# A change to a kernel

A Trainium2 kernel in raw Bass. Each change is traced through the code before it is run; then its result is given, and at the end why.

## The inputs

The reference program's inputs, by name, type and shape:

~~~text
x: float32 [1024, 128]
src: int32 [32768]
dst: int32 [32768]
edge_attr_64: float32 [32768, 64]
L0_gnn_mW1: float32 [320, 256]
L0_gnn_mb1: float32 [256]
L0_gnn_mW2: float32 [256, 256]
L0_gnn_mb2: float32 [256]
L0_gnn_mW3: float32 [256, 128]
L0_gnn_mb3: float32 [128]
L0_gnn_uW1: float32 [384, 256]
L0_gnn_ub1: float32 [256]
L0_gnn_uW2: float32 [256, 256]
L0_gnn_ub2: float32 [256]
L0_gnn_uW3: float32 [256, 128]
L0_gnn_ub3: float32 [128]
L1_gnn_W: float32 [128, 128]
L1_gnn_b: float32 [128]
~~~

## The kernel

This version passes the check below. Parts that the changes do not touch are left out, as marked.

~~~python
from contextlib import ExitStack
import concourse.bass as bass
from concourse import mybir
P = 128
ALU = mybir.AluOpType
ACT = mybir.ActivationFunctionType
F32 = mybir.dt.float32
F32R = mybir.dt.float32r
BF16 = mybir.dt.bfloat16
F16 = mybir.dt.float16
I32 = mybir.dt.int32
AX_X = mybir.AxisListType.X
LN_EPS = 1e-5
def gnn_preln_kernel(nc, x, src_cols, dst_cols, edge_attr_t, mW1, mb1, mW2, mb2_cols, mW3, mb3,
                     uW1, ub1_cols, uW2, ub2_cols, uW3, ub3, gcn_W, gcn_b, out):
    N, D = x.shape
    TILES = src_cols.shape[1]
    ED = edge_attr_t.shape[0]
    H = mW2.shape[0]
    NC = N // P
    KH = H // P
    GT = 4
    GE = GT * P
    GROUPS = TILES // GT
    HB = 512
    NH = N // HB
    HC = NC // NH
    halves_by_m = [(n, m) for n in range(NH) for m in range(KH)]
    VT = 10
    NW = 32
    WD = N // NW
    WK = WD * NC
    KR, KN, KP = 3, 86, 88
    MORE = NW * TILES
    WARM = 12
    PAD = 2 * VT
    HOT = 2
    PAIR_ATT = 32
    DR, DN, DP = 3, 342, 344
    IN_ROWS = (0, 2)
    assert D == P and 2 * ED == P and H == 2 * P and GROUPS % 2 == 0
    table_a = nc.dram_tensor("table_a", [N, H], F32).ap()
    table_b = nc.dram_tensor("table_b", [N, H], F32).ap()
    with ExitStack() as ctx:
        def sb(name, shape, dt=F32):
            return ctx.enter_context(nc.sbuf_tensor(name, shape, dt))
        def sem(name):
            return ctx.enter_context(nc.semaphore(name))
        bank = [ctx.enter_context(nc.psum_tensor(f"bank{i}", [P, HB], F32)) for i in range(8)]
# ... lines 50 to 54 left out
        u1_bank = [bank[2:4], bank[4:6]]
        u2_bank = [bank[6:8], bank[0:2]]
        u3_bank = bank[2:4]
        h2t_bank = bank[4:6]
        xw_bank = bank[6:8]
        agg_bank = bank[0:4]
        x_sb = sb("x_sb", [P, NC, D])
        ends_i = sb("ends_i", [P, 2, TILES], I32)
        src_i, dst_i = ends_i[:, 0, :], ends_i[:, 1, :]
# ... lines 64 to 76 left out
        gw_sb = sb("gw_sb", [P, D])
        gb_all = sb("gb_all", [P, D])
        iota_h = sb("iota_h", [P, DR * DN], F16)
        ident = sb("ident", [P, P])
        ones_col = sb("ones_col", [P, 1])
        w2_hi = sb("w2_hi", [P, KH, H], F32R)
# ... lines 83 to 87 left out
        mv = sb("mv", [P, NC, 2])
        root = sb("root", [P, 2, NC])
        inv_root = sb("inv_root", [P, 2, NC])
        rstd, dinv = inv_root[:, 0, :], inv_root[:, 1, :]
        h_sb = sb("h_sb", [P, NC, D])
# ... lines 93 to 113 left out
        rows_i = sb("rows_i", [1, 2 * NW], I32)
# ... lines 115 to 122 left out
        ct_sb = sb("ct_sb", [P, NC, N])
# ... lines 124 to 128 left out
        deg_in = sb("deg_in", [P, NC])
        cnt = sb("cnt", [P, NC])
        cb3 = sb("cb3", [P, NC, D])
        e_raw = sb("e_raw", [P, 2, GE])
        h1_hi = sb("h1_hi", [P, 2, KH, GE], F32R)
        h1_lo = sb("h1_lo", [P, 2, KH, GE], F32R)
        h2_sb = sb("h2_sb", [P, KH, GE])
        m_hi = sb("m_hi", [P, 2, GT, D], F32R)
        m_lo = sb("m_lo", [P, 2, GT, D], F32R)
        inc = sb("inc", [P, GT, DR * DN], F32R)
        dist = sb("dist", [P, GT, DR * DP], F16)
        h_hi, h_lo = inc[:, 2, 0:N], inc[:, 3, 0:N]
        w1_hi, w1_lo = inc[:, 1, 0:2 * H], inc[:, 1, 2 * H:4 * H]
        iota_f = ct_sb[:, 0, :]
        xb_sb = x_sb
        h_t = cb3[:, :, :].rearrange("p c d -> p (c d)")
        tab_all = tab_sb[:, :, :, :].rearrange("p c t n -> p (c t n)")
        got = tab_all.rearrange("p (b t s n) -> p b t s n", b=2, t=GT, s=2)
        u_a = tab_all[:, 0:KH * N].rearrange("p (k n) -> p k n", k=KH)
        sum_t = tab_all[:, KH * N:KH * N + N]
        x1_sb = tab_all[:, KH * N + N:KH * N + 2 * N].rearrange("p (c d) -> p c d", c=NC)
        tail_sb = oh_key[:, :, :, :, :].rearrange("p h t r n -> p (h t r n)").bitcast(F32)
        y_sb = tail_sb[:, 0:N].rearrange("p (c d) -> p c d", c=NC)
        o_sb = tail_sb[:, N:2 * N].rearrange("p (c d) -> p c d", c=NC)
        ld_x = [sem("ld_x0"), sem("ld_x1")]
        ld_idx = sem("ld_idx")
        ld_w1 = sem("ld_w1")
# ... lines 156 to 163 left out
        h_ready = sem("h_ready")
# ... lines 165 to 194 left out
        into_ready = sem("into_ready")
# ... lines 196 to 205 left out
        z2_psum = sem("z2_psum")
# ... lines 207 to 215 left out
        u1_added = sem("u1_added")
# ... lines 217 to 221 left out
        var2_ready = sem("var2_ready")
        std2_ready = sem("std2_ready")
        h2n_ready = sem("h2n_ready")
        h2t_psum = sem("h2t_psum")
        h2t_ready = sem("h2t_ready")
        xw_psum = sem("xw_psum")
        y_ready = sem("y_ready")
        agg_psum = sem("agg_psum")
        pre_ready = sem("pre_ready")
        gelu_ready = sem("gelu_ready")
        out_ready = sem("out_ready")
        stored = sem("stored")
        block = ctx.enter_context(nc.Block())
        def exists(g):
            return not isinstance(g, int) or 0 <= g < GROUPS
        def wait(engine, semaphore, value):
            if not isinstance(value, int) or value > 0:
                engine.wait_ge(semaphore, value)
        LAST_W = 2 * (NW - 1)
        def made_in(i):
            return 0 <= i and i + 1 < NW
        def summed_in(b, i):
            return b == 0 and 0 <= i < NW
        FIRST = -2
        def is_first(g):
            return isinstance(g, int) and g == 0
        def run_groups(engine, group, start, after=None):
            for g in range(start, GROUPS + 1):
                group(g, g % 2, g // 2)
                if after and g in after:
                    after[g]()
        @block.sync
        def _(sp):
            for n in range(NH):
                sp.dma_start(x_sb[:, n * HC:(n + 1) * HC, :],
                             x[n * HB:(n + 1) * HB, :].rearrange("(c p) d -> p c d", p=P)).then_inc(ld_x[n], 16)
            sp.dma_start(w1_sb[:, :, :], mW1[0:2 * D, :].rearrange("(k p) n -> p k n", p=P)).then_inc(ld_w1, 16)
            sp.dma_start(u1_sb[:, :, :], uW1.rearrange("(k p) n -> p k n", p=P)).then_inc(ld_u, 16)
            sp.dma_start(w2_sb[:, :, :], mW2.rearrange("(k p) n -> p k n", p=P)).then_inc(ld_u, 16)
            sp.dma_start(dst_i, dst_cols).then_inc(ld_idx, 16)
            sp.dma_start(src_i, src_cols).then_inc(ld_idx, 16)
            sp.dma_start(b1_all[:, :], mb1.partition_broadcast(P)).then_inc(ld_b1, 16)
            loads = [
                (w1e_sb[0:ED, :], mW1[2 * D:2 * D + ED, :]),
                (w1e_sb[ED:P, :], mW1[2 * D:2 * D + ED, :]),
                (ub1_sb[:, :], ub1_cols),
                (b2_sb[:, :], mb2_cols),
                (w3_sb[:, :, :], mW3.rearrange("(k p) n -> p k n", p=P)),
                (b3_all[:, :], mb3.partition_broadcast(P)),
                (u2_sb[:, :, :], uW2.rearrange("(k p) n -> p k n", p=P)),
                (ub2_sb[:, :], ub2_cols),
                (u3_sb[:, :, :], uW3.rearrange("(k p) n -> p k n", p=P)),
                (ub3_all[:, :], ub3.partition_broadcast(P)),
                (gw_sb[:, :], gcn_W),
                (gb_all[:, :], gcn_b.partition_broadcast(P)),
            ]
            for to, frm in loads:
                sp.dma_start(to, frm).then_inc(ld_w, 16)
            def load_edges(g, b):
                cols = edge_attr_t[:, bass.ds(g * GE, GE)]
                sp.dma_start(e_raw[0:ED, b, :], cols).then_inc(e_loaded[b], 16)
                sp.dma_start(e_raw[ED:P, b, :], cols).then_inc(e_loaded[b], 16)
            load_edges(0, 0)
            load_edges(1, 1)
            for pair in range(NC // 2):
                sp.wait_ge(tab_a_ready, pair + 1)
                rows = slice(2 * pair * P, 2 * (pair + 1) * P)
                sp.dma_start(table_a[rows, :].rearrange("(c p) n -> p c n", p=P),
                             tab_sb[:, 2 * pair:2 * pair + 2, 0, :]).then_inc(tab_a_stored, 16)
            for pair in range(NC // 2):
                sp.wait_ge(tab_b_ready, pair + 1)
                rows = slice(2 * pair * P, 2 * (pair + 1) * P)
                sp.dma_start(table_b[rows, :].rearrange("(c p) n -> p c n", p=P),
                             tab_sb[:, 2 * pair:2 * pair + 2, 1, :]).then_inc(tab_b_stored, 16)
            for i in range(GROUPS // 2 - 1):
                for b in range(2):
                    sp.wait_ge(z1t_psum, KH * (2 * i + b) + KH)
                    load_edges(2 * i + b + 2, b)
            for pair in range(NC // 2):
                sp.wait_ge(out_ready, pair + 1)
                rows = slice(2 * pair * P, 2 * (pair + 1) * P)
                sp.dma_start(out[rows, :].rearrange("(c p) d -> p c d", p=P),
                             o_sb[:, 2 * pair:2 * pair + 2, :]).then_inc(stored, 16)
            sp.wait_ge(stored, 16 * NC // 2)
        @block.gpsimd
        def _(pool):
            steps = [0]
            def step(ins):
                steps[0] += 1
                ins.then_inc(pool_step, 1)
                pool.wait_ge(pool_step, steps[0])
# ... lines 313 to 340 left out
            pool.wait_ge(ld_idx, 32)
            pool.wait_ge(tab_a_stored, 16 * NC // 2)
            def gather_a(g, t):
                b, tile = g % 2, g * GT + t
                nc.gpsimd.indirect_dma_start(
                    got[:, b, t, 0, :], None, table_a,
                    bass.IndirectOffsetOnAxis(ap=ends_i[:, 0, tile:tile + 1], axis=0),
                ).then_inc(ga_done[b][t], 16)
            def gather_b(g, t):
                b, tile = g % 2, g * GT + t
                nc.gpsimd.indirect_dma_start(
                    got[:, b, t, 1, :], None, table_b,
                    bass.IndirectOffsetOnAxis(ap=ends_i[:, 1, tile:tile + 1], axis=0),
                ).then_inc(gb_done[b][t], 16)
            for t in range(GT):
                gather_a(0, t)
            pool.wait_ge(tab_b_stored, 16 * NC // 2)
            for t in range(GT):
                gather_b(0, t)
            for g in range(1, GROUPS):
                if g >= 2:
                    pool.wait_ge(z1t_psum, KH * (g - 1))
                for t in range(GT):
                    gather_a(g, t)
                    gather_b(g, t)
            pool.wait_ge(ld_w, 16 * 12)
            nc.gpsimd.tensor_tensor(xb_sb[:, :, :], x_sb[:, :, :],
                                    ub3_all[:, :].unsqueeze(1).broadcast_to([P, NC, D]), ALU.add).then_inc(xb_ready, 1)
        @block.tensor
        def _(pe):
            pe.wait_ge(consts_pool, 7)
            def turn_ends():
                pe.wait_ge(ends_ready, 1)
                for half in range(2):
                    mm = nc.tensor.transpose(bank[6][:, half * P:(half + 1) * P], dst_f[:, half * P:(half + 1) * P], ident[:, :])
                mm.then_inc(ends_turned, 1)
            def spread_ends():
                pe.wait_ge(end_mm_ready, 1)
                for which in range(2):
                    for half in range(2):
                        col = end_mm[:, half, which:which + 1].broadcast_to([P, NW])
                        mm = nc.tensor.matmul(bank[7][0:NW, (2 * which + half) * P:(2 * which + half + 1) * P], col,
                                              ident[:, :], start=(which == 0 and half == 0), stop=True,
                                              skip_group_check=True)
                mm.then_inc(end_mm_psum, 1)
            def turn_starts():
                pe.wait_ge(lo_ready, 1)
                nc.tensor.matmul(bank[6][0:1, 0:NW], lo_c[:, :], ident[0:NW, 0:NW], start=True, stop=True,
                                 skip_group_check=True)
                nc.tensor.matmul(bank[6][0:1, NW:2 * NW], more_c[:, :], upto[:, :], start=False, stop=True,
                                 skip_group_check=True).then_inc(lo_psum, 1)
            def keep_busy(times):
                for _ in range(times):
                    nc.tensor.matmul(bank[5][:, 0:P], ident[:, :], ident[:, :], start=True, stop=True)
# ... lines 395 to 488 left out
            def window(w):
                pe.wait_ge(w_hot, 2 * w + 2)
                wait(pe, w_out, w)
                for j in range(VT):
                    mm = nc.tensor.matmul(bank[2][:, 0:KR * KN], oh_low[:, w % HOT, j, :], oh_key[:, w % HOT, j, :, 0:KN],
                                          start=(j == 0), stop=(j == VT - 1), skip_group_check=True)
                mm.then_inc(w_psum, 1)
            def more_windows():
                pe.wait_ge(w_out, NW)
                visits = pe.value_load(rows_i[0:1, 2 * NW - 1:2 * NW], min_val=1, max_val=MORE)
                with pe.Fori(0, visits) as v:
                    pe.wait_ge(more_hot, v + 1)
                    nc.tensor.matmul(bank[2][:, 0:KR * KN], oh_low[:, 0, 0, :], oh_key[:, 0, 0, :, 0:KN],
                                     start=True, stop=True, skip_group_check=True).then_inc(more_psum, 1)
            def count_ends():
                pe.wait_ge(into_ready, 1)
                for c in range(NC):
                    mm = nc.tensor.matmul(bank[2][:, HB // 2 + HC * 4 + c:HB // 2 + HC * 4 + c + 1], into_part[:, c * P:(c + 1) * P], ones_col[:, :],
                                          start=(c == 0), stop=True, skip_group_check=True)
                mm.then_inc(into_psum, 1)
            def add_bias_of_sums():
                pe.wait_ge(cb3_ready, 1)
                for c in range(NC):
                    mm = nc.tensor.matmul(acc_bank[c // 4][:, (c % 4) * P:(c % 4 + 1) * P], cb3[:, c, :], ident[:, :],
                                          start=False, stop=(c % 4 == 3), skip_group_check=True)
                    if c % 4 == 3:
                        mm.then_inc(sums_ready, 1)
            def group(g, b, i):
                now, nxt, past = exists(g), exists(g + 1), exists(g - 1)
                if now:
                    second_layer(g, b, 0)
                    second_layer(g, b, 1)
                if g == LAST_W + 1:
                    more_windows()
                if nxt:
                    first_layer(g + 1, 1 - b, i + b, 0)
                if past:
                    scatter(g - 1, 1 - b, 0)
                if nxt:
                    first_layer(g + 1, 1 - b, i + b, 1)
                if now:
                    messages(g)
                if g == LAST_W + 1:
                    count_ends()
                if summed_in(b, i):
                    window(i)
                if past:
                    scatter(g - 1, 1 - b, 1)
                    scatter(g - 1, 1 - b, 2)
                    scatter(g - 1, 1 - b, 3)
            turn_starts()
            pe.wait_ge(uh_ready, KH * NH)
            pe.wait_ge(w_lo_ready, 4)
            pe.wait_ge(ld_w, 16 * 12)
# ... lines 543 to 545 left out
            for n, m in halves_by_m:
                if m == 0:
                    pe.wait_ge(sum_ready[n], 1)
                nc.tensor.matmul(u1_bank[n][m][:, :], u1_sb[:, 1, m * P:(m + 1) * P], sum_t[:, n * HB:(n + 1) * HB],
                                 start=True, stop=True).then_inc(u1_psum, 1)
            def update_second(n, m):
                if m == 0:
                    pe.wait_ge(u1_ready, KH * (n + 1))
                for kk in range(KH):
                    mm = nc.tensor.matmul(u2_bank[n][m][:, :], u2_sb[:, kk, m * P:(m + 1) * P],
                                          uh_sb[:, kk, n * HB:(n + 1) * HB], start=(kk == 0), stop=(kk == KH - 1))
                mm.then_inc(u2_psum, 1)
            def update_third(n):
                pe.wait_ge(u2_ready, KH * (n + 1))
                for c in range(n * HC, (n + 1) * HC):
                    for kk in range(KH):
                        mm = nc.tensor.matmul(u3_bank[n][:, (c % HC) * D:(c % HC + 1) * D],
                                              u_a[:, kk, c * P:(c + 1) * P], u3_sb[:, kk, :],
                                              start=(kk == 0 and c % HC == 0), stop=(kk == KH - 1), skip_group_check=True)
                mm.then_inc(u3_psum, 1)
# ... lines 566 to 568 left out
            update_third(0)
            update_second(1, 1)
            update_third(1)
            def turn_h(n):
                pe.wait_ge(h2n_ready, n + 1)
                for c in range(n * HC, (n + 1) * HC):
                    mm = nc.tensor.transpose(h2t_bank[n][:, (c % HC) * P:(c % HC + 1) * P], h_sb[:, c, :], ident[:, :])
                mm.then_inc(h2t_psum, 1)
            def times_w(n):
                pe.wait_ge(h2t_ready, n + 1)
                for c in range(n * HC, (n + 1) * HC):
                    mm = nc.tensor.matmul(xw_bank[n][:, (c % HC) * D:(c % HC + 1) * D], h_t[:, c * P:(c + 1) * P],
                                          gw_sb[:, :], start=(c % HC == 0), stop=True, skip_group_check=True)
                mm.then_inc(xw_psum, 1)
            def aggregate(n, chunks):
                pe.wait_ge(y_ready, n + 1)
                for c in chunks:
                    for s in range(n * HC, (n + 1) * HC):
                        mm = nc.tensor.matmul(agg_bank[c // 2][:, (c % 2) * D:(c % 2 + 1) * D],
                                              ct_sb[:, s, c * P:(c + 1) * P], y_sb[:, s, :],
                                              start=(s == 0 and c % 2 == 0), stop=(s == NC - 1), skip_group_check=True)
                    if n == NH - 1:
                        mm.then_inc(agg_psum, 1)
            turn_h(0)
            times_w(0)
            aggregate(0, range(2))
            turn_h(1)
            aggregate(0, range(2, NC - 2))
            times_w(1)
            aggregate(0, range(NC - 2, NC))
            aggregate(1, range(NC))
        @block.scalar
        def _(act):
            for n in range(NH):
                half, cols = slice(n * HC, (n + 1) * HC), slice(n * H, (n + 1) * H)
                act.wait_ge(var_ready, n + 1)
                nc.scalar.activation(root[:, 0, half], root[:, 0, half], ACT.Sqrt).then_inc(std_ready, 1)
                if n == 0:
                    act.wait_ge(ld_w1, 16)
                nc.scalar.copy(w1_hi[:, cols], w1_sb[:, n, :]).then_inc(w_hi_ready, 1)
            act.wait_ge(ld_u, 32)
            nc.scalar.activation(u_node[:, 1, :], u1_sb[:, 2, :], ACT.Copy, scale=-1.0).then_inc(u_node_ready, 1)
            nc.scalar.copy(w2_hi[:, :, :], w2_sb[:, :, :]).then_inc(w_hi_ready, 1)
            for n in range(NH):
                act.wait_ge(ht_psum, n + 1)
                nc.scalar.activation(h_hi[:, n * HB:(n + 1) * HB], bank[n][:, :], ACT.Relu).then_inc(h_hi_ready, 1)
            for pair in range(NC // 2):
                act.wait_ge(tab_psum, pair + 1)
                nc.scalar.copy(tab_sb[:, 2 * pair:2 * pair + 2, 0, :],
                               tab_bank[pair][:, :].rearrange("p (c n) -> p c n", c=2)).then_inc(tab_a_ready, 1)
            def relu_first(g, b, k):
                act.wait_ge(z1t_psum, KH * g + k + 1)
                wait(act, z2_psum, 2 * g - 2)
                nc.scalar.activation(h1_hi[:, b, k, :], z1t_bank[k][:, :], ACT.Relu).then_inc(h1_hi_ready, 1)
            def relu_second(g, m):
                act.wait_ge(z2_psum, 2 * g + m + 1)
                wait(act, m_psum, g)
                nc.scalar.activation(h2_sb[:, m, :], z2_bank[m][:, :], ACT.Relu, bias=b2_sb[:, m:m + 1]).then_inc(h2_ready, 1)
            def distance(g, t):
                wait(act, inc_ready, GT * g + (t - 3))
                to, of = dist[:, t, 0:N], iota_h[:, 0:N]
                if t in IN_ROWS:
                    to = dist[:, t, :].rearrange("p (r n) -> p r n", r=DR)[:, :, 0:DN]
                    of = iota_h[:, :].rearrange("p (r n) -> p r n", r=DR)
                nc.scalar.activation(to, of, ACT.Abs,
                                     bias=neg_mid[:, bass.ds(g * GT + t, 1)]).then_inc(dist_ready, 1)
            def high_messages(g, b):
                act.wait_ge(m_psum, g + 1)
                wait(act, scattered, GT * (g - 1))
                nc.scalar.copy(m_hi[:, b, :, :].rearrange("p t d -> p (t d)"), msg_bank[:, :]).then_inc(m_hi_ready, 1)
            def group(g, b, i):
                now, nxt, past = exists(g), exists(g + 1), exists(g - 1)
                if now:
                    relu_second(g, 0)
                if past:
                    distance(g - 1, 2)
                if now:
                    relu_second(g, 1)
                if nxt:
                    relu_first(g + 1, 1 - b, 0)
                if past:
                    distance(g - 1, 3)
                if nxt:
                    relu_first(g + 1, 1 - b, 1)
                if now:
                    distance(g, 0)
                    high_messages(g, b)
                    distance(g, 1)
                if summed_in(b, i):
                    window_out(i)
            def window_out(w):
                act.wait_ge(w_psum, w + 1)
                nc.scalar.copy(ct_sb[:, :, bass.ds(w * WD, WD)],
                               bank[2][:, 0:WK].rearrange("p (d a) -> p a d", a=NC)).then_inc(w_out, 1)
            act.wait_ge(ld_w, 16 * 12)
            for k in range(KH * NH):
                m, n = k // NH, k % NH
                act.wait_ge(uh_psum, k + 1)
                nc.scalar.activation(uh_sb[:, m, n * HB:(n + 1) * HB], bank[k % 2][:, :], ACT.Identity,
                                     bias=ub1_sb[:, m:m + 1]).then_inc(uh_ready, 1)
            act.wait_ge(mids_ready, 1)
            run_groups(act, group, FIRST + 1)
            act.wait_ge(sums_ready, 1)
            nc.scalar.copy(sum_t[:, 0:HB], acc_bank[0][:, :]).then_inc(sum_ready[0], 1)
            for k, (n, m) in enumerate(halves_by_m):
                act.wait_ge(u1_added, k + 1)
                nc.scalar.activation(uh_sb[:, m, n * HB:(n + 1) * HB], uh_sb[:, m, n * HB:(n + 1) * HB],
                                     ACT.Relu).then_inc(u1_ready, 1)
            for k, (n, m) in enumerate(halves_by_m):
                act.wait_ge(u2_psum, k + 1)
                nc.scalar.activation(u_a[:, m, n * HB:(n + 1) * HB], u2_bank[n][m][:, :], ACT.Relu,
                                     bias=ub2_sb[:, m:m + 1]).then_inc(u2_ready, 1)
            for n in range(NH):
                half = slice(n * HC, (n + 1) * HC)
                act.wait_ge(var2_ready, n + 1)
                nc.scalar.activation(root[:, :, half], root[:, :, half], ACT.Sqrt).then_inc(std2_ready, 1)
                act.wait_ge(h2t_psum, n + 1)
                nc.scalar.activation(h_t[:, n * HB:(n + 1) * HB], h2t_bank[n][:, :], ACT.Relu).then_inc(h2t_ready, 1)
            for pair in range(NC // 2):
                part = slice(2 * pair, 2 * pair + 2)
                act.wait_ge(pre_ready, pair + 1)
                nc.scalar.activation(o_sb[:, part, :], o_sb[:, part, :], ACT.Gelu).then_inc(gelu_ready, 1)
        @block.vector
        def _(dve):
            steps = [0]
            def step(ins):
                steps[0] += 1
                ins.then_inc(dve_step, 1)
            def settle():
                dve.wait_ge(dve_step, steps[0])
            def row_stats(rows, chunks, ready):
                for c in chunks:
                    step(nc.vector.bn_stats(stats[:, c, :], rows[:, c, :]))
                settle()
                for c in chunks:
                    step(nc.vector.bn_aggr(mv[:, c, :], stats[:, c, :]))
                settle()
                part = slice(chunks[0], chunks[-1] + 1)
                nc.vector.tensor_scalar(root[:, 0, part], mv[:, part, 1], LN_EPS, None, ALU.add).then_inc(ready, 1)
            def normalise(rows, chunks, roots, final):
                part = slice(chunks[0], chunks[-1] + 1)
                step(nc.vector.reciprocal(inv_root[:, 0:roots, part], root[:, 0:roots, part]))
                settle()
                for c in chunks:
                    hh = nc.vector.tensor_scalar(h_sb[:, c, :], rows[:, c, :], mv[:, c, 0:1], rstd[:, c:c + 1],
                                                 ALU.subtract, ALU.mult)
                hh.then_inc(final, 1)
            dve.wait_ge(consts_pool, 7)
            step(nc.vector.tensor_copy(iota_h[:, 0:N], iota_f[:, :]))
# ... lines 718 to 720 left out
                row_stats(x_sb, range(n * HC, (n + 1) * HC), var_ready)
            for n in range(NH):
                dve.wait_ge(std_ready, n + 1)
                normalise(x_sb, range(n * HC, (n + 1) * HC), 1, h_ready)
            for n in range(NH):
                part = slice(n * HB, (n + 1) * HB)
                dve.wait_ge(h_hi_ready, n + 1)
                nc.vector.scalar_tensor_tensor(h_lo[:, part], bank[n][:, :], 0.0, h_hi[:, part].bitcast(F32),
                                               ALU.max, ALU.subtract).then_inc(h_lo_ready, 1)
            dve.wait_ge(u_node_ready, 2)
            nc.vector.tensor_copy(u_node_hi[:, :, :], u_node[:, :, :]).then_inc(u_hi_ready, 1)
# ... lines 732 to 747 left out
            step(nc.vector.tensor_reduce(end_mm[:, :, 0], turned, AX_X, ALU.min))
            nc.vector.tensor_reduce(end_mm[:, :, 1], turned, AX_X, ALU.max).then_inc(end_mm_ready, 1)
            dve.wait_ge(ld_b1, 16)
            for pair in range(NC // 2):
# ... lines 752 to 755 left out
            def low_first(g, b, k):
                dve.wait_ge(h1_hi_ready, KH * g + k + 1)
                nc.vector.scalar_tensor_tensor(h1_lo[:, b, k, :], z1t_bank[k][:, :], 0.0,
                                               h1_hi[:, b, k, :].bitcast(F32), ALU.max,
                                               ALU.subtract).then_inc(h1_lo_ready, 1)
            def low_messages(g, b):
                dve.wait_ge(m_hi_ready, g + 1)
                nc.vector.tensor_tensor(m_lo[:, b, :, :].rearrange("p t d -> p (t d)"), msg_bank[:, :],
                                        m_hi[:, b, :, :].rearrange("p t d -> p (t d)").bitcast(F32),
                                        ALU.subtract).then_inc(m_lo_ready, 1)
# ... lines 766 to 775 left out
            def group(g, b, i):
                now, nxt, past = exists(g), exists(g + 1), exists(g - 1)
                makes = made_in(i)
                if makes:
                    tile0 = window_tile(i + 1)
                    one_hots(i + 1, tile0, b, (0, 1))
                if past:
                    incidence(g - 1, 1)
                if nxt:
                    add_pairs(g + 1, 1 - b, i + b)
                if makes:
                    one_hots(i + 1, tile0, b, (2,))
                if past:
                    incidence(g - 1, 2)
                if nxt:
                    low_first(g + 1, 1 - b, 0)
                if past:
                    incidence(g - 1, 3)
                if makes:
                    one_hots(i + 1, tile0, b, (3,))
                if nxt:
                    low_first(g + 1, 1 - b, 1)
                if makes:
                    one_hots(i + 1, tile0, b, (4,))
                if now:
                    incidence(g, 0)
                    low_messages(g, b)
                if summed_in(b, i):
                    window_sums(i)
            def add_pairs(g, b, n):
                for half in range(2):
                    tiles = slice(2 * half, 2 * half + 2)
                    for t in (2 * half, 2 * half + 1):
                        dve.wait_ge(ga_done[b][t], 16 * (n + 1))
                        dve.wait_ge(gb_done[b][t], 16 * (n + 1))
                    nc.vector.tensor_tensor(got[:, b, tiles, 0, :], got[:, b, tiles, 0, :], got[:, b, tiles, 1, :],
                                            ALU.add).then_inc(pair_added, 1)
            def window_tile(w):
                return dve.value_load(rows_i[0:1, bass.ds(w, 1)], min_val=0, max_val=TILES - 1)
            def one_hot(slot, j, tile, base):
                nc.vector.tensor_scalar(oh_low[:, slot, j, :], iota_h[:, 0:P], low_f[:, bass.ds(tile, 1)], None, ALU.is_equal)
                return nc.vector.tensor_scalar(oh_key[:, slot, j, :, 0:KN],
                                               iota_h[:, 0:KR * KN].rearrange("p (r n) -> p r n", r=KR), key_f[:, bass.ds(tile, 1)], base,
                                               ALU.subtract, ALU.is_equal)
            def one_hots(w, tile0, half, tiles):
                if tiles[0] == 0:
                    wait(dve, w_psum, w - 1)
                base = minus_base[:, bass.ds(w, 1)]
                for t in tiles:
                    j = half * (VT // 2) + t
                    hot = one_hot(w % HOT, j, tile0 + j, base)
                    if t == VT // 2 - 1:
                        hot.then_inc(w_hot, 1)
            def window_sums(w):
                dve.wait_ge(w_out, w + 1)
                counts = ct_sb[:, :, bass.ds(w * WD, WD)]
                nc.vector.tensor_reduce(into_part[:, bass.ds(w * WD, WD)], counts.rearrange("p a d -> p d a"),
                                        AX_X, ALU.add)
                nc.vector.tensor_reduce(from_part[:, bass.ds(w, 1), :].rearrange("p w a -> p (w a)"), counts,
                                        AX_X, ALU.add).then_inc(w_sums, 1)
            def more_windows():
# ... lines 837 to 840 left out
                def then(ins):
                    done[0] += 1
                    ins.then_inc(more_step, 1)
                STEPS = 15
                counts = bank[2][:, 0:WK]
                visits = dve.value_load(rows_i[0:1, 2 * NW - 1:2 * NW], min_val=1, max_val=MORE)
                with dve.Fori(0, visits) as v:
# ... lines 848 to 863 left out
                    tile = dve.value_load(more_i[0:1, 1:2], min_val=0, max_val=TILES + VT)
                    one_hot(0, 0, tile, minus_base[:, bass.ds(w, 1)]).then_inc(more_hot, 1)
                    dve.wait_ge(more_psum, v + 1)
                    then(nc.vector.tensor_reduce(add_into[:, :], counts.rearrange("p (d a) -> p d a", a=NC),
# ... lines 868 to 878 left out
                assert done[0] == STEPS
                nc.vector.tensor_reduce(deg_out[:, :], from_part[:, :, :].rearrange("p w a -> p a w"),
                                        AX_X, ALU.add).then_inc(into_ready, 1)
            def degrees():
                dve.wait_ge(into_psum, 1)
                step(nc.vector.tensor_copy(deg_in[:, :], bank[2][:, HB // 2 + HC * 4:HB // 2 + HC * 4 + NC]))
                settle()
                step(nc.vector.tensor_scalar(root[:, 1, :], deg_in[:, :], 1.0, None, ALU.add))
                dve.wait_ge(into_ready, 1)
                step(nc.vector.tensor_tensor(cnt[:, :], deg_in[:, :], deg_out[:, :], ALU.add))
                settle()
                nc.vector.tensor_tensor(cb3[:, :, :], b3_all[:, :].unsqueeze(1).broadcast_to([P, NC, D]),
                                        cnt[:, :].unsqueeze(2).broadcast_to([P, NC, D]), ALU.mult).then_inc(cb3_ready, 1)
            dve.wait_ge(end_mm_psum, 1)
            first, last = bank[7][0:NW, 0:TILES], bank[7][0:NW, TILES:2 * TILES]
# ... lines 894 to 914 left out
            settle()
            nc.vector.tensor_tensor(more_c[:, :], more_c[:, :], ident[0:NW, NW - 1:NW], ALU.add).then_inc(lo_ready, 1)
            def middles():
                step(nc.vector.tensor_tensor(neg_mid[:, :], src_f[:, 0:TILES], dst_f[:, 0:TILES], ALU.add))
# ... lines 919 to 926 left out
                settle()
                nc.vector.tensor_tensor(half_gap[:, :], half_gap[:, :], part_f[:, :], ALU.max).then_inc(mids_ready, 1)
                dve.wait_ge(mids_ready, 1)
            middles()
            dve.wait_ge(lo_psum, 1)
            step(nc.vector.tensor_copy(rows_f[:, :, :].rearrange("p a w -> p (a w)"), bank[6][0:1, 0:2 * NW]))
            settle()
            nc.vector.tensor_copy(rows_i[:, :], rows_f[:, :, :].rearrange("p a w -> p (a w)")).then_inc(rows_ready, 1)
            dve.wait_ge(rows_ready, 1)
            tile0 = window_tile(0)
            for half in range(2):
                one_hots(0, tile0, half, range(VT // 2))
            run_groups(dve, group, FIRST + 1, {LAST_W: more_windows, LAST_W + 1: degrees})
            dve.wait_ge(sums_ready, 2)
            nc.vector.tensor_copy(sum_t[:, HB:N], acc_bank[1][:, :]).then_inc(sum_ready[1], 1)
            for k, (n, m) in enumerate(halves_by_m):
                dve.wait_ge(u1_psum, k + 1)
                nc.vector.tensor_tensor(uh_sb[:, m, n * HB:(n + 1) * HB], u1_bank[n][m][:, :],
                                        uh_sb[:, m, n * HB:(n + 1) * HB], ALU.add).then_inc(u1_added, 1)
            chunks_of = [range(n * HC, (n + 1) * HC) for n in range(NH)]
            def residual(n):
                half = slice(n * HC, (n + 1) * HC)
                dve.wait_ge(u3_psum, n + 1)
                step(nc.vector.tensor_tensor(x1_sb[:, half, :].rearrange("p c d -> p (c d)"), u3_bank[n][:, :],
                                             xb_sb[:, half, :].rearrange("p c d -> p (c d)"), ALU.add))
            dve.wait_ge(xb_ready, 1)
            def scaled_by_root(n):
                dve.wait_ge(xw_psum, n + 1)
                for c in chunks_of[n]:
                    yy = nc.vector.tensor_scalar(y_sb[:, c, :], xw_bank[n][:, (c % HC) * D:(c % HC + 1) * D],
                                                 dinv[:, c:c + 1], None, ALU.mult)
                yy.then_inc(y_ready, 1)
            for n in range(NH):
                residual(n)
                settle()
                row_stats(x1_sb, chunks_of[n], var2_ready)
                if n == NH - 1:
                    scaled_by_root(0)
                dve.wait_ge(std2_ready, n + 1)
                normalise(x1_sb, chunks_of[n], 2, h2n_ready)
            scaled_by_root(NH - 1)
            dve.wait_ge(y_ready, NH)
            for c in range(NC):
                step(nc.vector.scalar_tensor_tensor(o_sb[:, c, :], y_sb[:, c, :], dinv[:, c:c + 1], gb_all[:, :],
                                                    ALU.mult, ALU.add))
            settle()
            def before_gelu(pair):
                dve.wait_ge(agg_psum, 2 * (pair + 1))
                for c in (2 * pair, 2 * pair + 1):
                    pre = nc.vector.scalar_tensor_tensor(o_sb[:, c, :], agg_bank[pair][:, (c % 2) * D:(c % 2 + 1) * D],
                                                         dinv[:, c:c + 1], o_sb[:, c, :], ALU.mult, ALU.add)
                pre.then_inc(pre_ready, 1)
            def after_gelu(pair):
                part = slice(2 * pair, 2 * pair + 2)
                dve.wait_ge(gelu_ready, pair + 1)
                nc.vector.tensor_tensor(o_sb[:, part, :], o_sb[:, part, :], x1_sb[:, part, :],
                                        ALU.add).then_inc(out_ready, 1)
# ... lines 984 to 988 left out
def kernel(**inputs):
# ... lines 990 to 994 left out
    def columns(v, n):
        return np.ascontiguousarray(v.reshape(-1, n).T)
    def row(v):
        return np.ascontiguousarray(v.reshape(1, -1))
    L = "L0_gnn_"
# ... lines 1000 to 1014 left out
    args = [nc.dram_tensor(k, list(v.shape), mybir.dt.from_np(v.dtype), kind="ExternalInput").ap()
            for k, v in arrays.items()]
    out = nc.dram_tensor("out", list(a["x"].shape), F32, kind="ExternalOutput").ap()
# ... lines 1018 to 1021 left out
~~~

## The check

Each version is built for the chip and then run in the instruction-level simulator with its race detector on. The run must end, and the outputs must be finite and agree with the reference within bounds. A version can fail by a data race, a semaphore race, a deadlock, NaN or inf, wrong values, a read of memory that it has not written, or a refusal by the build. The simulator fills memory that was never written with NaN and refuses most reads of bytes that still belong to an earlier tile.

## Change 1, to the kernel above

~~~diff
--- before.py
+++ after.py
@@ -34,6 +34,8 @@
     MORE = NW * TILES
     WARM = 12
     PAD = 2 * VT
+    CAP = 4096
+    PIECES = NC * NC
     HOT = 2
     PAIR_ATT = 32
     DR, DN, DP = 3, 342, 344
@@ -55,9 +57,8 @@
         u1_bank = [bank[2:4], bank[4:6]]
         u2_bank = [bank[6:8], bank[0:2]]
         u3_bank = bank[2:4]
-        h2t_bank = bank[4:6]
-        xw_bank = bank[6:8]
-        agg_bank = bank[0:4]
+        agg_bank = bank[4:6]
+        xw_bank = [bank[6], bank[7], bank[0], bank[1]]
         x_sb = sb("x_sb", [P, NC, D])
         ends_i = sb("ends_i", [P, 2, TILES], I32)
         src_i, dst_i = ends_i[:, 0, :], ends_i[:, 1, :]
@@ -129,27 +130,34 @@
         deg_in = sb("deg_in", [P, NC])
         cnt = sb("cnt", [P, NC])
         cb3 = sb("cb3", [P, NC, D])
+        passes_f = sb("passes_f", [1, 2])
+        passes_i = sb("passes_i", [1, 2], I32)
+        zero_r = sb("zero_r", [1, P], F32R)
+        mark = sb("mark", [1, 1])
+        scale_h = sb("scale_h", [P, NC])
         e_raw = sb("e_raw", [P, 2, GE])
-        h1_hi = sb("h1_hi", [P, 2, KH, GE], F32R)
-        h1_lo = sb("h1_lo", [P, 2, KH, GE], F32R)
+        ring = sb("ring", [P, GT * DR * DN + 4 * KH * GE], F32R)
         h2_sb = sb("h2_sb", [P, KH, GE])
         m_hi = sb("m_hi", [P, 2, GT, D], F32R)
         m_lo = sb("m_lo", [P, 2, GT, D], F32R)
-        inc = sb("inc", [P, GT, DR * DN], F32R)
         dist = sb("dist", [P, GT, DR * DP], F16)
+        inc = ring[:, 0:GT * DR * DN].rearrange("p (t n) -> p t n", t=GT)
+        h1_hi, h1_lo = [ring[:, GT * DR * DN + k * 2 * KH * GE:GT * DR * DN + (k + 1) * 2 * KH * GE].rearrange(
+            "p (b k e) -> p b k e", b=2, k=KH) for k in range(2)]
+        ct_r = ring[:, GT * DR * DN - GT * N:GT * DR * DN + 4 * KH * GE]
+        ct_all = ct_sb[:, :, :].rearrange("p c n -> p (c n)")
         h_hi, h_lo = inc[:, 2, 0:N], inc[:, 3, 0:N]
         w1_hi, w1_lo = inc[:, 1, 0:2 * H], inc[:, 1, 2 * H:4 * H]
         iota_f = ct_sb[:, 0, :]
         xb_sb = x_sb
-        h_t = cb3[:, :, :].rearrange("p c d -> p (c d)")
+        agg_sb = cb3[:, :, :].rearrange("p c d -> p (c d)")
         tab_all = tab_sb[:, :, :, :].rearrange("p c t n -> p (c t n)")
         got = tab_all.rearrange("p (b t s n) -> p b t s n", b=2, t=GT, s=2)
         u_a = tab_all[:, 0:KH * N].rearrange("p (k n) -> p k n", k=KH)
         sum_t = tab_all[:, KH * N:KH * N + N]
         x1_sb = tab_all[:, KH * N + N:KH * N + 2 * N].rearrange("p (c d) -> p c d", c=NC)
         tail_sb = oh_key[:, :, :, :, :].rearrange("p h t r n -> p (h t r n)").bitcast(F32)
-        y_sb = tail_sb[:, 0:N].rearrange("p (c d) -> p c d", c=NC)
-        o_sb = tail_sb[:, N:2 * N].rearrange("p (c d) -> p c d", c=NC)
+        o_sb = tail_sb[:, 0:N].rearrange("p (c d) -> p c d", c=NC)
         ld_x = [sem("ld_x0"), sem("ld_x1")]
         ld_idx = sem("ld_idx")
         ld_w1 = sem("ld_w1")
@@ -222,11 +230,15 @@
         var2_ready = sem("var2_ready")
         std2_ready = sem("std2_ready")
         h2n_ready = sem("h2n_ready")
-        h2t_psum = sem("h2t_psum")
-        h2t_ready = sem("h2t_ready")
+        passes_ready = sem("passes_ready")
+        zero_ready = sem("zero_ready")
+        self_added = sem("self_added")
+        ct_pass = sem("ct_pass")
+        agg_pass = sem("agg_pass")
+        h_part_hi = sem("h_part_hi")
+        h_part_lo = sem("h_part_lo")
+        agg_ready = sem("agg_ready")
         xw_psum = sem("xw_psum")
-        y_ready = sem("y_ready")
-        agg_psum = sem("agg_psum")
         pre_ready = sem("pre_ready")
         gelu_ready = sem("gelu_ready")
         out_ready = sem("out_ready")
@@ -366,6 +378,11 @@
             pool.wait_ge(ld_w, 16 * 12)
             nc.gpsimd.tensor_tensor(xb_sb[:, :, :], x_sb[:, :, :],
                                     ub3_all[:, :].unsqueeze(1).broadcast_to([P, NC, D]), ALU.add).then_inc(xb_ready, 1)
+            pool.wait_ge(into_ready, 1)
+            diagonal = ct_all[:, 0:(NC - 1) * (N + P)].rearrange("p (s n) -> p s n", n=N + P)[:, :, 0:P]
+            nc.gpsimd.tensor_tensor(diagonal, diagonal, ident[:, :].unsqueeze(1).broadcast_to([P, NC - 1, P]), ALU.add)
+            diagonal = ct_all[:, (NC - 1) * (N + P):NC * N]
+            nc.gpsimd.tensor_tensor(diagonal, diagonal, ident[:, :], ALU.add).then_inc(self_added, 1)
         @block.tensor
         def _(pe):
             pe.wait_ge(consts_pool, 7)
@@ -510,7 +527,7 @@
                 pe.wait_ge(cb3_ready, 1)
                 for c in range(NC):
                     mm = nc.tensor.matmul(acc_bank[c // 4][:, (c % 4) * P:(c % 4 + 1) * P], cb3[:, c, :], ident[:, :],
-                                          start=False, stop=(c % 4 == 3), skip_group_check=True)
+                                          start=False, stop=(c % 4 == 3), is_transpose=True, skip_group_check=True)
                     if c % 4 == 3:
                         mm.then_inc(sums_ready, 1)
             def group(g, b, i):
@@ -569,34 +586,34 @@
             update_third(0)
             update_second(1, 1)
             update_third(1)
-            def turn_h(n):
-                pe.wait_ge(h2n_ready, n + 1)
+            def times_w(n):
+                pe.wait_ge(agg_ready, n + 1)
                 for c in range(n * HC, (n + 1) * HC):
-                    mm = nc.tensor.transpose(h2t_bank[n][:, (c % HC) * P:(c % HC + 1) * P], h_sb[:, c, :], ident[:, :])
-                mm.then_inc(h2t_psum, 1)
-            def times_w(n):
-                pe.wait_ge(h2t_ready, n + 1)
-                for c in range(n * HC, (n + 1) * HC):
-                    mm = nc.tensor.matmul(xw_bank[n][:, (c % HC) * D:(c % HC + 1) * D], h_t[:, c * P:(c + 1) * P],
-                                          gw_sb[:, :], start=(c % HC == 0), stop=True, skip_group_check=True)
-                mm.then_inc(xw_psum, 1)
-            def aggregate(n, chunks):
-                pe.wait_ge(y_ready, n + 1)
-                for c in chunks:
-                    for s in range(n * HC, (n + 1) * HC):
-                        mm = nc.tensor.matmul(agg_bank[c // 2][:, (c % 2) * D:(c % 2 + 1) * D],
-                                              ct_sb[:, s, c * P:(c + 1) * P], y_sb[:, s, :],
-                                              start=(s == 0 and c % 2 == 0), stop=(s == NC - 1), skip_group_check=True)
-                    if n == NH - 1:
-                        mm.then_inc(agg_psum, 1)
-            turn_h(0)
+                    mm = nc.tensor.matmul(xw_bank[c // 2][:, (c % 2) * D:(c % 2 + 1) * D], agg_sb[:, c * P:(c + 1) * P],
+                                          gw_sb[:, :], start=(c % 2 == 0), stop=True, skip_group_check=True)
+                    if c % 2:
+                        mm.then_inc(xw_psum, 1)
+            pe.wait_ge(u1_added, KH * NH)
+            pe.wait_ge(zero_ready, 1)
+            for n in range(NH):
+                mm = nc.tensor.matmul(agg_bank[n][:, :], zero_r[:, :], w2_hi[0:1, :, :].rearrange("p k n -> p (k n)"),
+                                      start=True, stop=False, skip_group_check=True)
+            mm.then_inc(agg_pass, 1)
+            pe.wait_ge(passes_ready, 1)
+            passes = pe.value_load(passes_i[0:1, 0:1], min_val=1, max_val=2)
+            with pe.Fori(0, passes) as v:
+                pe.wait_ge(ct_pass, v + 1)
+                for half in range(NH):
+                    for part, ready in ((m_hi, h_part_hi), (m_lo, h_part_lo)):
+                        pe.wait_ge(ready, half + 1)
+                        for s in range(HC):
+                            for n in range(NH):
+                                col = (half * HC + s) * N + n * HB
+                                mm = nc.tensor.matmul(agg_bank[n][:, :], part[:, half, s, :], ct_r[:, col:col + HB],
+                                                      start=False, stop=False, skip_group_check=True)
+                mm.then_inc(agg_pass, 1)
             times_w(0)
-            aggregate(0, range(2))
-            turn_h(1)
-            aggregate(0, range(2, NC - 2))
             times_w(1)
-            aggregate(0, range(NC - 2, NC))
-            aggregate(1, range(NC))
         @block.scalar
         def _(act):
             for n in range(NH):
@@ -682,8 +699,13 @@
                 half = slice(n * HC, (n + 1) * HC)
                 act.wait_ge(var2_ready, n + 1)
                 nc.scalar.activation(root[:, :, half], root[:, :, half], ACT.Sqrt).then_inc(std2_ready, 1)
-                act.wait_ge(h2t_psum, n + 1)
-                nc.scalar.activation(h_t[:, n * HB:(n + 1) * HB], h2t_bank[n][:, :], ACT.Relu).then_inc(h2t_ready, 1)
+                act.wait_ge(h2n_ready, n + 1)
+                nc.scalar.activation(m_hi[:, n, :, :], h_sb[:, half, :], ACT.Relu).then_inc(h_part_hi, 1)
+            act.wait_ge(passes_ready, 1)
+            passes = act.value_load(passes_i[0:1, 0:1], min_val=1, max_val=2)
+            act.wait_ge(agg_pass, passes + 1)
+            for n in range(NH):
+                nc.scalar.copy(agg_sb[:, n * HB:(n + 1) * HB], agg_bank[n][:, :]).then_inc(agg_ready, 1)
             for pair in range(NC // 2):
                 part = slice(2 * pair, 2 * pair + 2)
                 act.wait_ge(pre_ready, pair + 1)
@@ -705,9 +727,9 @@
                 settle()
                 part = slice(chunks[0], chunks[-1] + 1)
                 nc.vector.tensor_scalar(root[:, 0, part], mv[:, part, 1], LN_EPS, None, ALU.add).then_inc(ready, 1)
-            def normalise(rows, chunks, roots, final):
+            def normalise(rows, chunks, final):
                 part = slice(chunks[0], chunks[-1] + 1)
-                step(nc.vector.reciprocal(inv_root[:, 0:roots, part], root[:, 0:roots, part]))
+                step(nc.vector.reciprocal(inv_root[:, 0, part], root[:, 0, part]))
                 settle()
                 for c in chunks:
                     hh = nc.vector.tensor_scalar(h_sb[:, c, :], rows[:, c, :], mv[:, c, 0:1], rstd[:, c:c + 1],
@@ -721,7 +743,7 @@
                 row_stats(x_sb, range(n * HC, (n + 1) * HC), var_ready)
             for n in range(NH):
                 dve.wait_ge(std_ready, n + 1)
-                normalise(x_sb, range(n * HC, (n + 1) * HC), 1, h_ready)
+                normalise(x_sb, range(n * HC, (n + 1) * HC), h_ready)
             for n in range(NH):
                 part = slice(n * HB, (n + 1) * HB)
                 dve.wait_ge(h_hi_ready, n + 1)
@@ -879,6 +901,15 @@
                 assert done[0] == STEPS
                 nc.vector.tensor_reduce(deg_out[:, :], from_part[:, :, :].rearrange("p w a -> p a w"),
                                         AX_X, ALU.add).then_inc(into_ready, 1)
+            def count_passes():
+                step(nc.vector.tensor_scalar(passes_f[:, 0:1], rows_i[:, 2 * NW - 1:2 * NW], float(P),
+                                             float(VT * P + CAP), ALU.mult, ALU.add))
+                settle()
+                step(nc.vector.tensor_scalar(passes_f[:, 0:1], passes_f[:, 0:1], float(2 * CAP) - 0.5, None, ALU.is_gt))
+                settle()
+                step(nc.vector.tensor_scalar(passes_i[:, 0:1], passes_f[:, 0:1], 1.0, None, ALU.add))
+                nc.vector.tensor_scalar(passes_i[:, 1:2], passes_f[:, 0:1], float(PIECES - 1), 1.0, ALU.mult,
+                                        ALU.add).then_inc(passes_ready, 1)
             def degrees():
                 dve.wait_ge(into_psum, 1)
                 step(nc.vector.tensor_copy(deg_in[:, :], bank[2][:, HB // 2 + HC * 4:HB // 2 + HC * 4 + NC]))
@@ -936,13 +967,29 @@
             tile0 = window_tile(0)
             for half in range(2):
                 one_hots(0, tile0, half, range(VT // 2))
-            run_groups(dve, group, FIRST + 1, {LAST_W: more_windows, LAST_W + 1: degrees})
+            run_groups(dve, group, FIRST + 1, {1: count_passes, LAST_W: more_windows, LAST_W + 1: degrees})
+            def round_counts(chunks):
+                for c in chunks:
+                    rounded = nc.vector.tensor_copy(ct_r[:, c * N:(c + 1) * N], ct_sb[:, c, :])
+                return rounded
+            def rest_of_counts():
+                dve.wait_ge(agg_pass, 2)
+                pieces = dve.value_load(passes_i[0:1, 1:2], min_val=1, max_val=PIECES)
+                with dve.Fori(0, pieces) as u:
+                    part = bass.ds(u * P, P)
+                    nc.vector.tensor_tensor(ct_r[:, part], ct_all[:, part], ct_r[:, part].bitcast(F32), ALU.subtract)
+                nc.vector.memset(mark[:, :], 0.0).then_inc(ct_pass, 1)
+            dve.wait_ge(self_added, 1)
+            dve.wait_ge(z2_psum, KH * GROUPS)
+            round_counts(range(HC, NC))
+            nc.vector.tensor_scalar(zero_r[:, :], iota_h[0:1, 0:P], 0.0, None, ALU.mult).then_inc(zero_ready, 1)
             dve.wait_ge(sums_ready, 2)
             nc.vector.tensor_copy(sum_t[:, HB:N], acc_bank[1][:, :]).then_inc(sum_ready[1], 1)
             for k, (n, m) in enumerate(halves_by_m):
                 dve.wait_ge(u1_psum, k + 1)
                 nc.vector.tensor_tensor(uh_sb[:, m, n * HB:(n + 1) * HB], u1_bank[n][m][:, :],
                                         uh_sb[:, m, n * HB:(n + 1) * HB], ALU.add).then_inc(u1_added, 1)
+            round_counts(range(HC)).then_inc(ct_pass, 1)
             chunks_of = [range(n * HC, (n + 1) * HC) for n in range(NH)]
             def residual(n):
                 half = slice(n * HC, (n + 1) * HC)
@@ -950,31 +997,34 @@
                 step(nc.vector.tensor_tensor(x1_sb[:, half, :].rearrange("p c d -> p (c d)"), u3_bank[n][:, :],
                                              xb_sb[:, half, :].rearrange("p c d -> p (c d)"), ALU.add))
             dve.wait_ge(xb_ready, 1)
-            def scaled_by_root(n):
-                dve.wait_ge(xw_psum, n + 1)
+            def low_part(n):
+                half = slice(n * HC, (n + 1) * HC)
+                dve.wait_ge(h_part_hi, n + 1)
+                nc.vector.scalar_tensor_tensor(m_lo[:, n, :, :], h_sb[:, half, :], 0.0, m_hi[:, n, :, :].bitcast(F32),
+                                               ALU.max, ALU.subtract).then_inc(h_part_lo, 1)
+            for n in range(NH):
+                half = slice(n * HC, (n + 1) * HC)
+                residual(n)
+                settle()
+                row_stats(x1_sb, chunks_of[n], var2_ready)
+                if n:
+                    low_part(n - 1)
+                dve.wait_ge(std2_ready, n + 1)
+                step(nc.vector.reciprocal(inv_root[:, :, half], root[:, :, half]))
+                settle()
+                step(nc.vector.tensor_tensor(scale_h[:, half], rstd[:, half], dinv[:, half], ALU.mult))
+                settle()
                 for c in chunks_of[n]:
-                    yy = nc.vector.tensor_scalar(y_sb[:, c, :], xw_bank[n][:, (c % HC) * D:(c % HC + 1) * D],
-                                                 dinv[:, c:c + 1], None, ALU.mult)
-                yy.then_inc(y_ready, 1)
-            for n in range(NH):
-                residual(n)
-                settle()
-                row_stats(x1_sb, chunks_of[n], var2_ready)
-                if n == NH - 1:
-                    scaled_by_root(0)
-                dve.wait_ge(std2_ready, n + 1)
-                normalise(x1_sb, chunks_of[n], 2, h2n_ready)
-            scaled_by_root(NH - 1)
-            dve.wait_ge(y_ready, NH)
-            for c in range(NC):
-                step(nc.vector.scalar_tensor_tensor(o_sb[:, c, :], y_sb[:, c, :], dinv[:, c:c + 1], gb_all[:, :],
-                                                    ALU.mult, ALU.add))
-            settle()
+                    hh = nc.vector.tensor_scalar(h_sb[:, c, :], x1_sb[:, c, :], mv[:, c, 0:1], scale_h[:, c:c + 1],
+                                                 ALU.subtract, ALU.mult)
+                hh.then_inc(h2n_ready, 1)
+            low_part(NH - 1)
+            rest_of_counts()
             def before_gelu(pair):
-                dve.wait_ge(agg_psum, 2 * (pair + 1))
+                dve.wait_ge(xw_psum, pair + 1)
                 for c in (2 * pair, 2 * pair + 1):
-                    pre = nc.vector.scalar_tensor_tensor(o_sb[:, c, :], agg_bank[pair][:, (c % 2) * D:(c % 2 + 1) * D],
-                                                         dinv[:, c:c + 1], o_sb[:, c, :], ALU.mult, ALU.add)
+                    pre = nc.vector.scalar_tensor_tensor(o_sb[:, c, :], xw_bank[pair][:, (c % 2) * D:(c % 2 + 1) * D],
+                                                         dinv[:, c:c + 1], gb_all[:, :], ALU.mult, ALU.add)
                 pre.then_inc(pre_ready, 1)
             def after_gelu(pair):
                 part = slice(2 * pair, 2 * pair + 2)
~~~

### Trace

1. Hunks in order.
   - Constants CAP=4096 and PIECES=NC*NC.
   - `agg_bank` becomes banks 4-5; `xw_bank` becomes 6, 7, 0, 1.
   - New small tensors. `ring` holds the former `inc`, `h1_hi`, `h1_lo`, and `ct_r` is laid over it. `agg_sb` takes the bytes of `cb3`; `y_sb` goes and `o_sb` moves to its offset.
   - Semaphores are swapped.
   - Pool adds a diagonal into `ct_sb`.
   - PE: `is_transpose=True` on the bias sums; a new aggregate loop with a run-time trip count.
   - ACT: ReLU into `m_hi`, then a copy of the aggregate.
   - DVE: `count_passes`, `round_counts`, `rest_of_counts`, `low_part`, a scaled normalise, and a new `before_gelu`.

2. Sizes. NH=2 and HC=GT=4 give N=1024 and NC=8. GT*DR*DN = 4*1026 = 4104. `inc` is ring 0..4103, `h1_hi` 4104..6151, `h1_lo` 6152..8199. `ct_r` is 8..8199, 8192 wide, which equals NC*N. Chunks 0-3 of `ct_r` fall in ring 8..4103 (`inc`), chunks 4-7 in 4104..8199 (both h1 buffers). The new tensors add about 141 words per partition, under 600 bytes; the total cannot be formed because many allocations are left out.

3. Does `round_counts(range(HC, NC))` overwrite h1 while it is read? It follows `dve.wait_ge(z2_psum, KH * GROUPS)`. `relu_second` waits for 2*g+m+1, so the last increment belongs to the last second-layer product. `second_layer` is left out, but that count covers both output halves of the last group. DVE had also met every `h1_hi_ready`. The scatters may still read `inc`, whose bytes end at 4103, so nothing overlaps.

4. Chunks 0-3 are rounded after `dve.wait_ge(sums_ready, 2)` and the u1 loop. `sums_ready` is raised by PE after the last scatter calls, and PE matmuls complete in program order. The `inc` bytes are then free.

5. The Pool diagonal: s*(N+P) is 0, 1152, ..., 6912 for s=0..6, and the slice 0..8063 splits into 7 rows of 1152. The last block is 8064..8191. Each is `ct_sb[p, s, s*128+p]`, the self loop. The wait is `into_ready`, raised by DVE at the end of `more_windows`, after DVE had waited for every `w_out`. That function is partly left out; its printed last reduce carries the increment, and the DVE queue is FIFO. DVE waits for `self_added` before it reads. Two Pool instructions follow each other with only the second counted: their bytes are disjoint, each core keeps its own partitions, and the second completes only when every core is through it. `degrees` uses `into_part` and `from_part`, formed earlier, so +1 is not counted twice.

6. `count_passes`: `rows_i` was waited on through `rows_ready`. The flag is set when visits*128+1280+4096 > 8191.5, that is from 22 visits. With 21 visits an entry is at most 1280+2688+1 = 3969, below CAP. `passes_i` is (1, 1) or (2, 64). Its first write carries only `dve_step`, but precedes the counted write in a FIFO engine.

7. DVE itself never waits for `passes_ready` before `dve.value_load(passes_i[0:1, 1:2]...)`. Is that read stale? It follows `agg_pass` 2. PE raises value 1 at the zero products, then waits for `passes_ready`, then raises 2 in trip 0. The order is transitive through PE, so the load is safe.

8. Loop counts. One pass: PE waits `ct_pass` 1, raises `agg_pass` to 2; ACT waits for 2; DVE rewrites only columns 0..127 after PE finished reading. Two passes: DVE subtracts pieces 0..63 (8192 columns), the memset raises `ct_pass` to 2, PE's trip 1 runs, `agg_pass` is 3, and ACT waits for 3. DVE reaches `rest_of_counts` after both `low_part` calls, so PE trip 0 is never starved. No cycle results.

9. The ReLU chain: DVE n=0 raises `h2n_ready` 1; ACT writes `m_hi[:, 0]`. DVE n=1 raises `var2_ready` 2 before `low_part(0)` waits for `h_part_hi` 1; ACT needs only `h2n_ready` 1 for that. Finally `h2n_ready` 2, `h_part_hi` 2, `low_part(1)`. The earlier PE readers of `m_hi`/`m_lo` are scatters, finished before `sums_ready`. `inv_root`, then `scale_h`, each have `settle()` before use.

10. PSUM. Banks 4-5 were u1's second half; `pe.wait_ge(u1_added, KH * NH)` precedes the zero products. Those products have K=1, `zero_r` is iota times 0, `w2_hi` is finite, and 2*256 columns fill one bank, so start=True sets 512 zeros. Later start=False products add on all 128 rows. A bank never closed by stop=True is not an obstacle: the Trainium skill's PSUM page says `last_mm` has no observable effect, and `skip_group_check=True` is set. ACT reads after the final `agg_pass`.

11. Banks 6, 7, 0, 1 were last read by ACT's u2 ReLU, before its `agg_ready`, which PE awaits. Each pair has its own bank and `xw_psum` rises after the odd chunk, so DVE reads bank 6 while PE writes 7. `agg_sb` overwrites `cb3` after PE's transposes of it; `agg_pass` orders that. The old `o_sb` bytes were one-hot operands, last read by PE long before `xw_psum`.

12. Arithmetic: the product of `m_hi`/`m_lo` [src, d] and `ct_r` [src, dest] gives [d, dest], the stationary operand for `gw_sb`, hence [dest, D]. Source dinv is inside `scale_h`, positive, so ReLU commutes. Destination dinv and bias are in `before_gelu`. `y*dinv` is replaced by the diagonal. Counts up to 4096 are intended to be exact in F32R.

13. `is_transpose=True` with start=False: would it overwrite the message sums? The PSUM page confines "never accumulates" to 1- or 2-byte elements, and records that an fp32 transpose sets the written bits. `cb3`, `ident` and the bank are all fp32. On that reading the bias product still adds, and cb3.T @ I is the same value. The simulator's treatment of this form is not fully settled by the skill; residual risk is wrong values.

14. Weighing. No printed line gives a race, a missing wait or an illegal operand. The riskiest new access is the overlay of `ct_r` on live h1 and `inc`, closed by the `z2_psum` and `sums_ready` waits; the accumulating fp32 transpose is the main remaining doubt. The forecast is that the version passes.

Verdict before the run: it passes the check (chance of passing: 77 in 100).

### Result

The version passed the check.

## Why change 1 passed

A near version failed with a data race:

~~~text
PsumBankConflict: PSUM bank conflict (core 0): DVE READ(bank6) and the earlier PE WRITE(bank6) both use PSUM bank 6, partitions 0-31, and nothing orders them: the earlier instruction is PE instruction #3462 and engine DVE is only synchronized with PE instructions through #3460.
Prior Instruction I-6413 :  PE Matmult out=[dt.float32@bank6_set+384:[[512, 128], [1, 128]]] in=[dt.float32@gw_sb_set:[[128, 128], [1, 128]], dt.float32@cb3_set+384:[[1024, 128], [1, 128]]] start_tensor_calc=False stop_tensor_calc=True tile_size=(128, 128) tile_position=(0, 0)  update:S[xw_psum]++1
[cut]
~~~

From that version to this one:

~~~diff
--- before.py
+++ after.py
@@ -59,5 +59,5 @@
         u3_bank = bank[2:4]
         agg_bank = bank[4:6]
-        xw_bank = bank[6:8]
+        xw_bank = [bank[6], bank[7], bank[0], bank[1]]
         x_sb = sb("x_sb", [P, NC, D])
         ends_i = sb("ends_i", [P, 2, TILES], I32)
@@ -590,6 +590,6 @@
                 pe.wait_ge(agg_ready, n + 1)
                 for c in range(n * HC, (n + 1) * HC):
-                    mm = nc.tensor.matmul(xw_bank[n][:, (c % HC) * D:(c % HC + 1) * D], agg_sb[:, c * P:(c + 1) * P],
-                                          gw_sb[:, :], start=(c % HC == 0), stop=True, skip_group_check=True)
+                    mm = nc.tensor.matmul(xw_bank[c // 2][:, (c % 2) * D:(c % 2 + 1) * D], agg_sb[:, c * P:(c + 1) * P],
+                                          gw_sb[:, :], start=(c % 2 == 0), stop=True, skip_group_check=True)
                     if c % 2:
                         mm.then_inc(xw_psum, 1)
@@ -1024,5 +1024,5 @@
                 dve.wait_ge(xw_psum, pair + 1)
                 for c in (2 * pair, 2 * pair + 1):
-                    pre = nc.vector.scalar_tensor_tensor(o_sb[:, c, :], xw_bank[c // HC][:, (c % HC) * D:(c % HC + 1) * D],
+                    pre = nc.vector.scalar_tensor_tensor(o_sb[:, c, :], xw_bank[pair][:, (c % 2) * D:(c % 2 + 1) * D],
                                                          dinv[:, c:c + 1], gb_all[:, :], ALU.mult, ALU.add)
                 pre.then_inc(pre_ready, 1)
~~~

The place that breaks most easily is the hand-over of `times_w` to `before_gelu`. The change makes PE raise `xw_psum` at every odd chunk instead of once per half, so DVE starts on pair 0 while PE is still writing pair 1.

In the near version `xw_bank = bank[6:8]` put chunks 0 to 3 in bank 6. The message names PE #3462, a write to `bank6` at column 384 fed from `cb3` at 384, which is chunk 3. DVE was synchronized only through #3460, which fits chunk 1's increment. DVE's two reads for pair 0 touch columns 0 to 255 of the same bank, so the columns are disjoint but the bank is not.

The deciding rule is in the message and agrees with the Trainium skill's PSUM page: two engines in one bank and 32-partition quadrant collide whatever the columns. The passing version's `xw_bank = [bank[6], bank[7], bank[0], bank[1]]`, indexed by `c // 2`, gives each pair its own bank, so `dve.wait_ge(xw_psum, pair + 1)` covers every write to the bank read.

The kernel before the change also used `bank[6:8]`, but incremented only after a half's four chunks, that is, after its whole bank. Reuse of banks 0 and 1 is ordered by ACT's `agg_ready`.

The trace in hindsight. The forecast was right. Step 11 decided it: "Each pair has its own bank and `xw_psum` rises after the odd chunk", the very point on which the near version failed. Recounted: 141 added words, a ring of 8200 with `ct_r` at 8, 22 visits for the second pass, and 64 pieces.

Step 13's doubt is settled for the simulator only; the accumulating fp32 transpose on a chip is not run. Step 3 rested on the left-out `second_layer`, step 5 partly on the left-out lines of `more_windows`.

To carry over. When a semaphore is raised more often so that a reader can start earlier on PSUM, check that no write still to come lands in the bank being read: disjoint columns of one bank and quadrant do not separate two engines.
